# Per-buffer completion semaphores for the layer-norm stores, with the combine gathers counting on the row-gather semaphores

A Trainium2 kernel in raw Bass, reviewed for correctness before it was run.

## The reference

~~~python
import numpy as np
import jax
import jax.numpy as jnp
def _softmax(x, axis=-1):
    return jax.nn.softmax(x, axis=axis)
def _gelu(x):
    return jax.nn.gelu(x, approximate=True)
def _silu(x):
    return jax.nn.silu(x)
def _sigmoid(x):
    return jax.nn.sigmoid(x)
def _layernorm(x, axis=-1, eps=1e-05):
    m = jnp.mean(x, axis=axis, keepdims=True)
    v = jnp.var(x, axis=axis, keepdims=True)
    return (x - m) / jnp.sqrt(v + eps)
def _scatter_add(tgt, idx, src, axis=0):
    return tgt.at[idx].add(src)
def _segment_sum(src, seg, n):
    return jax.ops.segment_sum(src, seg, n)
kernel_name = 'mk_gnn_ffn_d1_gnn_r8_4796fd'
def setup_inputs(seed: int=0):
    np.random.seed(seed)
    _w = jnp.asarray
    def _rec_inputs():
        import jax
        import jax.numpy as jnp
        _gk = jax.random.key(seed)
        x = -8.776e-05 + 1 * jax.random.normal(jax.random.fold_in(_gk, 1), (6250, 512), jnp.float32)
        src = jax.random.randint(jax.random.fold_in(_gk, 2), (100000,), 0, 6250, jnp.int32)
        dst = jax.random.randint(jax.random.fold_in(_gk, 3), (100000,), 0, 6250, jnp.int32)
        _o = jnp.argsort(dst, stable=True)
        src = src[_o]
        dst = dst[_o]
        return (x, src, dst)
    x, src, dst = _rec_inputs()
    def _L0_gnn_setup():
        import jax, jax.numpy as jnp
        import numpy as np
        N, E, D = (1250, 20000, 512)
        def _sage_layer(h, src, dst, W_self, W_neigh, b, n_nodes):
            agg = jax.ops.segment_sum(h[src], dst, num_segments=n_nodes)
            deg = jax.ops.segment_sum(jnp.ones_like(dst, dtype=h.dtype), dst, num_segments=n_nodes)
            h_neigh = agg / jnp.maximum(deg, 1.0)[:, None]
            return jax.nn.relu(h @ W_self + h_neigh @ W_neigh + b)
        key = jax.random.key(seed)
        ks = jax.random.split(key, 8)
        scale = 1.0 / np.sqrt(D)
        return {'feats': jax.random.normal(ks[0], (N, D), dtype=jnp.float32), 'src': jax.random.randint(ks[1], (E,), 0, N, dtype=jnp.int32), 'dst': jax.random.randint(ks[2], (E,), 0, N, dtype=jnp.int32), 'W_self1': jax.random.normal(ks[3], (D, D), dtype=jnp.float32) * scale, 'W_neigh1': jax.random.normal(ks[4], (D, D), dtype=jnp.float32) * scale, 'b1': jnp.zeros((D,), dtype=jnp.float32), 'W_self2': jax.random.normal(ks[5], (D, D), dtype=jnp.float32) * scale, 'W_neigh2': jax.random.normal(ks[6], (D, D), dtype=jnp.float32) * scale, 'b2': jnp.zeros((D,), dtype=jnp.float32)}
    _L0_gnn_all = _L0_gnn_setup()
    _L0_gnn_in = {k: v for k, v in _L0_gnn_all.items() if k in ('W_self1', 'W_neigh1', 'b1', 'W_self2', 'W_neigh2', 'b2')}
    del _L0_gnn_all
    def _L0_ffn_setup():
        import jax, jax.numpy as jnp
        import numpy as np
        EPS = 1e-05
        TOP_K = 2
        def _moe_forward(x, Wg, W1, b1, W2, b2, gamma, beta):
            B, S, D = x.shape
            xf = x.reshape(-1, D)
            logits = xf @ Wg
            topv, topi = jax.lax.top_k(logits, TOP_K)
            gate_w = jax.nn.softmax(topv, axis=-1)
            h = jax.nn.relu(jnp.einsum('td,edh->teh', xf, W1) + b1[None])
            y = jnp.einsum('teh,ehd->ted', h, W2) + b2[None]
            mu = jnp.mean(y, axis=-1, keepdims=True)
            var = jnp.mean((y - mu) ** 2, axis=-1, keepdims=True)
            y = (y - mu) / jnp.sqrt(var + EPS) * gamma[None] + beta[None]
            y_sel = jnp.take_along_axis(y, topi[:, :, None], axis=1)
            out = jnp.sum(gate_w[:, :, None] * y_sel, axis=1)
            return out.reshape(B, S, D)
        key = jax.random.key(seed)
        ks = jax.random.split(key, 8)
        B, S, D, H, E = (4, 256, 512, 512, 8)
        sd = lambda fan_in: 1.0 / np.sqrt(fan_in)
        x = jax.random.normal(ks[0], (B, S, D), dtype=jnp.float32)
        Wg = jax.random.uniform(ks[1], (D, E), jnp.float32, -sd(D), sd(D))
        W1 = jax.random.uniform(ks[2], (E, D, H), jnp.float32, -sd(D), sd(D))
        b1 = jax.random.uniform(ks[3], (E, H), jnp.float32, -sd(D), sd(D))
        W2 = jax.random.uniform(ks[4], (E, H, D), jnp.float32, -sd(H), sd(H))
        b2 = jax.random.uniform(ks[5], (E, D), jnp.float32, -sd(H), sd(H))
        gamma = jnp.ones((E, D), jnp.float32)
        beta = jnp.zeros((E, D), jnp.float32)
        return {'x': x, 'Wg': Wg, 'W1': W1, 'b1': b1, 'W2': W2, 'b2': b2, 'gamma': gamma, 'beta': beta}
    _L0_ffn_all = _L0_ffn_setup()
    _L0_ffn_in = {k: v for k, v in _L0_ffn_all.items() if k in ('Wg', 'W1', 'b1', 'W2', 'b2', 'gamma', 'beta')}
    del _L0_ffn_all
    return {'x': x, 'src': src, 'dst': dst, 'L0_gnn_W_self1': _L0_gnn_in['W_self1'], 'L0_gnn_W_neigh1': _L0_gnn_in['W_neigh1'], 'L0_gnn_b1': _L0_gnn_in['b1'], 'L0_gnn_W_self2': _L0_gnn_in['W_self2'], 'L0_gnn_W_neigh2': _L0_gnn_in['W_neigh2'], 'L0_gnn_b2': _L0_gnn_in['b2'], 'L0_ffn_Wg': _L0_ffn_in['Wg'], 'L0_ffn_W1': _L0_ffn_in['W1'], 'L0_ffn_b1': _L0_ffn_in['b1'], 'L0_ffn_W2': _L0_ffn_in['W2'], 'L0_ffn_b2': _L0_ffn_in['b2'], 'L0_ffn_gamma': _L0_ffn_in['gamma'], 'L0_ffn_beta': _L0_ffn_in['beta']}
def reference(x, src, dst, L0_gnn_W_self1, L0_gnn_W_neigh1, L0_gnn_b1, L0_gnn_W_self2, L0_gnn_W_neigh2, L0_gnn_b2, L0_ffn_Wg, L0_ffn_W1, L0_ffn_b1, L0_ffn_W2, L0_ffn_b2, L0_ffn_gamma, L0_ffn_beta):
    import jax
    import jax.numpy as jnp
    def _L0_gnn_ref(feats, src, dst, W_self1, W_neigh1, b1, W_self2, W_neigh2, b2):
        import jax, jax.numpy as jnp
        import numpy as np
        N, E, D = (1250, 20000, 512)
        def _sage_layer(h, src, dst, W_self, W_neigh, b, n_nodes):
            agg = jax.ops.segment_sum(h[src], dst, num_segments=n_nodes)
            deg = jax.ops.segment_sum(jnp.ones_like(dst, dtype=h.dtype), dst, num_segments=n_nodes)
            h_neigh = agg / jnp.maximum(deg, 1.0)[:, None]
            return jax.nn.relu(h @ W_self + h_neigh @ W_neigh + b)
        n_nodes = feats.shape[0]
        h = _sage_layer(feats, src, dst, W_self1, W_neigh1, b1, n_nodes)
        h = _sage_layer(h, src, dst, W_self2, W_neigh2, b2, n_nodes)
        return h
    def _L0_ffn_ref(x, Wg, W1, b1, W2, b2, gamma, beta):
        import jax, jax.numpy as jnp
        import numpy as np
        EPS = 1e-05
        TOP_K = 2
        def _moe_forward(x, Wg, W1, b1, W2, b2, gamma, beta):
            B, S, D = x.shape
            xf = x.reshape(-1, D)
            logits = xf @ Wg
            topv, topi = jax.lax.top_k(logits, TOP_K)
            gate_w = jax.nn.softmax(topv, axis=-1)
            h = jax.nn.relu(jnp.einsum('td,edh->teh', xf, W1) + b1[None])
            y = jnp.einsum('teh,ehd->ted', h, W2) + b2[None]
            mu = jnp.mean(y, axis=-1, keepdims=True)
            var = jnp.mean((y - mu) ** 2, axis=-1, keepdims=True)
            y = (y - mu) / jnp.sqrt(var + EPS) * gamma[None] + beta[None]
            y_sel = jnp.take_along_axis(y, topi[:, :, None], axis=1)
            out = jnp.sum(gate_w[:, :, None] * y_sel, axis=1)
            return out.reshape(B, S, D)
        return _moe_forward(x, Wg, W1, b1, W2, b2, gamma, beta)
    x = x + _L0_gnn_ref(_layernorm(x, axis=-1), src, dst, L0_gnn_W_self1, L0_gnn_W_neigh1, L0_gnn_b1, L0_gnn_W_self2, L0_gnn_W_neigh2, L0_gnn_b2)
    x = x + _L0_ffn_ref(_layernorm(x, axis=-1)[None], L0_ffn_Wg, L0_ffn_W1, L0_ffn_b1, L0_ffn_W2, L0_ffn_b2, L0_ffn_gamma, L0_ffn_beta)[0]
    return x
_drawn_inputs = setup_inputs
def setup_inputs(seed=0):
    import zlib
    import numpy as np
    out = dict(_drawn_inputs(seed))
    spreads = {'L0_gnn_b1': (0.0, 0.1),
     'L0_gnn_b2': (0.0, 0.1),
     'L0_ffn_gamma': (1.0, 0.2),
     'L0_ffn_beta': (0.0, 0.1)}
    factors = {}
    for name, (base, spread) in spreads.items():
        noise = np.random.default_rng([zlib.crc32(name.encode()), seed]).standard_normal(out[name].shape)
        drawn = base * np.exp(spread * noise) if base else spread * noise
        out[name] = jnp.asarray(drawn.astype(out[name].dtype))
    for name, factor in factors.items():
        out[name] = (out[name] * factor).astype(out[name].dtype)
    return out
~~~

## The kernel before

This version failed with a semaphore race:

~~~text
SemaphoreRace: Activation (I-2335) waits for semaphore $112 s_xn >= 144, which can be met by SP (I-98) (incremented it to 144) and also by SP (I-103) (incremented it to 176): on hardware the wait may pass after either.
~~~

Parts that the change does not touch are left out, as marked.

~~~python
from contextlib import ExitStack
import numpy as np
import concourse.bass as bass
from concourse import mybir
F32 = mybir.dt.float32
F32R = mybir.dt.float32r
I32 = mybir.dt.int32
U32 = mybir.dt.uint32
ALU = mybir.AluOpType
ACT = mybir.ActivationFunctionType
AX = mybir.AxisListType
P = 128
N, D, E = 6250, 512, 100000
NE = 8
KC = D // P
NT = -(-N // P)
LAST = N - P
EPS = 1e-5
PACK = 1024
ST = 17
RING = 6
EB, EP = 7, 112
ET = EB * EP
ETP = ET + ST
FAR = 1.0e6
CHUNKS = {0: 6, 6: 6, 12: 5}
SELW = 3
LN_ROWS = 4
LN_CH = -(-N // (P * LN_ROWS))
LN_BUF = 4
LN_LEFT = N - (LN_CH - 1) * P * LN_ROWS
assert 0 < LN_LEFT <= P
WSPLIT_AT = (6, 10)
REGION = (NT + 1) * P
YT = 2 * NT + NE + 1
TQ = YT + 1
CB = 7
def start_of(g):
    return min(g * P, LAST)
def build(nc, x, src, dst, w_self1, w_neigh1, b1, w_self2, w_neigh2, b2, Wg, W1, eb1, W2, eb2, gamma, beta, out):
    xn_d = nc.dram_tensor("xn_scratch", (N, D), F32, kind="Internal").ap()
    h1_d = nc.dram_tensor("h1_scratch", (N, D), F32, kind="Internal").ap()
    x2_d = nc.dram_tensor("x2_scratch", (N, D), F32, kind="Internal").ap()
    disp_d = nc.dram_tensor("dispatch_scratch", (NE * REGION, D), F32, kind="Internal").ap()
    y_d = nc.dram_tensor("expert_out_scratch", (YT * P, D), F32, kind="Internal").ap()
    with ExitStack() as ctx:
        def sem(name):
            return ctx.enter_context(nc.semaphore(name))
        def sbc(c, name, shape, dt=F32):
            return c.enter_context(nc.sbuf_tensor(name, shape, dt))
# ... lines 51 to 93 left out
        with ExitStack() as c1:
            ln_in = [sbc(c1, f"ln_in{i}", [P, LN_ROWS, D]) for i in range(LN_BUF)]
            ln_out = [sbc(c1, f"ln_out{i}", [P, LN_ROWS, D]) for i in range(LN_BUF)]
            ln_bst = [sbc(c1, f"ln_bst{i}", [P, LN_ROWS, 6]) for i in range(2)]
            ln_mv = [sbc(c1, f"ln_mv{i}", [P, LN_ROWS, 2]) for i in range(2)]
# ... lines 99 to 177 left out
            m_mv = sbc(c3, "m_mv", [P, 2])
            m_std = sbc(c3, "m_std", [P, 1])
            m_r = sbc(c3, "m_r", [P, 1])
            m_b = sbc(c3, "m_b", [P, 1])
            gam = sbc(c3, "gam", [P, 2, D])
            bet = sbc(c3, "bet", [P, 2, D])
        with ExitStack() as c4:
            c_y = sbc(c4, "c_y", [P, CB, 2, D])
            c_x = sbc(c4, "c_x", [P, CB, D])
            c_t = sbc(c4, "c_t", [P, CB, D])
            c_idx = sbc(c4, "c_idx", [P, CB, 2], I32)
        ps = ctx.enter_context(nc.psum_tensor("ps", [P, 8, 512], F32))
        aT_p, sT_p, dense_p, xT_p = (ps[:, i, :] for i in range(2, 6))
        lg_p, pre_p = ps[:, 6, 0:NE], ps[:, 7, 0:2 * NE]
        def agg_of(g):
            return ps[:, g % 2, :] if isinstance(g, int) else \
                ps[:, bass.ds(g % 2, 1), :].rearrange("p a d -> p (a d)")
        def deg_of(g):
            return ps[:, 6 + g % 2, 0:2] if isinstance(g, int) else \
                ps[:, bass.ds(g % 2 + 6, 1), 0:2].rearrange("p a d -> p (a d)")
        mxT_p, mh_p, mhT_p, my_p = (ps[:, i, :] for i in range(4))
        s_const = sem("s_const")
        s_constv = sem("s_constv")
        s_ln_in = [sem(f"s_ln_in{i}") for i in range(LN_BUF)]
        s_ln_st = sem("s_ln_st")
        s_ln_mv = sem("s_ln_mv")
        s_ln_std = sem("s_ln_std")
        s_ln_r = sem("s_ln_r")
        s_ln_b = sem("s_ln_b")
        s_ln_out = sem("s_ln_out")
        s_xn = sem("s_xn")
        s_pad = sem("s_pad")
        s_edges = sem("s_edges")
        s_tab = sem("s_tab")
        s_tabT = sem("s_tabT")
        s_raw = sem("s_raw")
        s_brow = sem("s_brow")
        s_raw_p = sem("s_raw_p")
        s_brow_p = sem("s_brow_p")
        s_split = sem("s_split")
        s_wset = sem("s_wset")
        s_wg = sem("s_wg")
        s_whi = sem("s_whi")
        s_wlo = sem("s_wlo")
        s_passed = sem("s_passed")
        s_bset = sem("s_bset")
        s_bstep = sem("s_bstep")
        s_const2 = sem("s_const2")
        s_cv2 = sem("s_cv2")
        s_gate = sem("s_gate")
        s_place = sem("s_place")
        s_yzero = sem("s_yzero")
        names = ("iota idx idxx hi lo seg hix lox segx node rdeg0 rdeg evac aggT aggHi aggLo self selfT selfHi "
                 "selfLo selfUsed dense res store xt bst mv std rstd nmr xn2 xT xTc logit lg mx ix e01 mask pref "
                 "run prod pos posi scat").split()
        L = [{n: sem(f"s{l + 1}_{n}") for n in names if (n[:4] != "rdeg" if l else n not in
              ("xt bst mv std rstd nmr xn2 xT xTc logit lg mx ix e01 mask pref run prod pos "
               "posi scat").split())} for l in range(2)]
        s_rows = [sem(f"s_rows{k}") for k in range(ST)]
        L_rows = [s_rows + [sem(f"s{l + 1}_rows_loop")] for l in range(2)]
        s_cnt = sem("s_cnt")
        s_gexp = sem("s_gexp")
        s_zero = sem("s_zero")
        M = {n: sem(f"m_{n}") for n in ("x xT xHi xLo h relu hT hHi hLo y bst mv std r b norm gam out "
                                        "store aff").split()}
        s_cidx = sem("s_cidx")
        s_cy = [sem(f"s_cy{j}") for j in range(CB)]
        s_cx = sem("s_cx")
        s_ct = sem("s_ct")
        s_cacc = sem("s_cacc")
        s_out = sem("s_out")
        CONST, CONSTV = 18, 11
        TAB_DONE = 26
        CNT_DONE = 26
        block = ctx.enter_context(nc.Block())
        def value(eng, cell, top):
            return eng.value_load(cell, min_val=0, max_val=top)
        def all_tiles(eng):
            return eng.value_load(tab_tiles[0:1, NE:NE + 1], min_val=2 * NT, max_val=YT - 1)
        def last_but_one(eng):
            return eng.value_load(tab_end[0:1, 0:1], min_val=2 * NT - 2, max_val=YT - 3)
        def weights_hi(act, n, par):
            act.wait_ge(s_raw, n * 32 + 32)
            for m in range(2):
                act.activation(wts[par][:, m, 0], w_raw[:, m], ACT.Copy).then_inc(s_whi, 1)
        def weights_lo(dve, n, par):
            for m in range(2):
                dve.wait_ge(s_whi, n * 2 + m + 1)
                dve.tensor_tensor(wts[par][:, m, 1], w_raw[:, m], wts[par][:, m, 0].bitcast(F32),
                                  ALU.subtract).then_inc(s_wlo, 1)
        def ln_part(t, c):
            return t[:] if c < LN_CH - 1 else t[0:LN_LEFT, 0:1]
        def ln_rows(c):
            return range(LN_ROWS if c < LN_CH - 1 else 1)
        def biases(dve, n, par):
            dve.wait_ge(s_brow, n * 32 + 32)
            for m in range(2):
                at = (n - 2) * 8 + m * 4
                dve.tensor_copy(bias[par][:, m, :], bias_raw[:, m, :]).then_inc(s_bstep, 1)
                dve.wait_ge(s_bstep, at + 1)
                dve.tensor_scalar(bias_t[:], bias[par][:, m, :].bitcast(F32), rsel[:, 1:2], None,
                                  ALU.mult).then_inc(s_bstep, 1)
                dve.tensor_scalar(bias_u[:], bias_raw[:, m, :], rsel[:, 0:1], None, ALU.mult).then_inc(s_bstep, 1)
                dve.wait_ge(s_bstep, at + 3)
                dve.tensor_tensor(bias[par][:, m, :], bias_t[:], bias_u[:], ALU.add).then_inc(s_bstep, 1)
            dve.wait_ge(s_bstep, (n - 1) * 8)
            dve.sem_inc(s_wset, 1)
        def alone(eng, semaphore, v):
            eng.wait_ge(semaphore, v)
            eng.sem_inc(s_passed, 1)
        def within(v, top):
            return v if isinstance(v, int) else v.with_bounds(min_val=0, max_val=top)
        def layer(eng, step, hooks, table, opening=None, tail=None, loop_end=None):
            back = max([d for fs in hooks.values() for _, d in fs] + [0])
            def tile(g):
                def cell(t, i):
                    return t[0:1, i:i + 1] if isinstance(g, int) else t[0:1, bass.ds(i, 1)]
                packed = value(eng, cell(table, g if table is tab_tile else g + 1), ET * PACK + ET)
                t0, n = within(packed // PACK, ET), within(packed % PACK, ET)
                if opening:
                    opening(g, t0)
                for k in range(ST + 1):
                    for f, d in hooks.get(k, []):
                        if not isinstance(g, int) or g >= d:
                            f(g - d)
                    if k < ST:
                        step(k, g, None, t0 + k)
                with eng.If_lt(eng.to_reg(0), eng.to_reg(n)):
                    x0 = value(eng, cell(tab_extra, g), NT * ET)
                    x1 = value(eng, cell(tab_extra, g + 1), NT * ET)
                    with eng.Fori(x0, x1) as x:
                        step(ST, g, x, within(t0 + ST + (x - x0), ETP - 1))
                    if loop_end:
                        loop_end(x1)
                if tail:
                    tail(g)
            for g in range(back + 1):
                tile(g)
            with eng.Fori(back + 1, NT) as g:
                tile(g)
            for g in range(NT, NT + back):
                for k in sorted(hooks):
                    for f, d in hooks[k]:
                        if g - d < NT:
                            f(g - d)
        def ring(k):
            return k % RING if k < ST else RING - 1
        def free_at(g, k):
            if k == ST:
                return g * ST + (ST // RING * RING + RING)
            if k >= RING:
                return g * ST + (k + 1)
            return g * ST + (RING + min(k - (ST % RING - 1), 0))
        def rows_at(t, n):
            return t[start_of(n):start_of(n) + P, :] if isinstance(n, int) else t[bass.ds(n * P, P), :]
        @block.sync
        def _(sp):
            def chunk_of(t, c):
                r0 = c * P * LN_ROWS
                return t[r0:r0 + P * LN_ROWS, :].rearrange("(p j) d -> p j d", p=P) if c < LN_CH - 1 else \
                    t[r0:N, :].rearrange("(p j) d -> p j d", j=1)
            def load_chunk(c):
                sp.dma_start(ln_part(ln_in[c % LN_BUF], c), chunk_of(x, c)).then_inc(s_ln_in[c % LN_BUF], 16)
            def store_chunk(c):
                sp.wait_ge(s_ln_out, c + 1)
                sp.dma_start(chunk_of(xn_d, c), ln_part(ln_out[c % LN_BUF], c)).then_inc(s_xn, 16)
            def load_set(n, wa, wb, ba, bb):
                if not (isinstance(n, int) and n == 0):
                    sp.wait_ge(s_wset, n)
                sp.dma_start(w_raw[:, 0], wa.rearrange("(k p) n -> p k n", p=P)).then_inc(s_raw, 16)
                sp.dma_start(w_raw[:, 1], wb.rearrange("(k p) n -> p k n", p=P)).then_inc(s_raw, 16)
                for j, b in enumerate((ba, bb)):
                    sp.dma_start(bias_raw[:, j, :], b.to_broadcast([2, D])).then_inc(s_brow, 16)
            load_chunk(0)
            sp.wait_ge(s_pad, 2)
            full = (EB - 1) * EP * P
            tail_rows = (E - full) // P
            for j, lst in enumerate((src, dst)):
                sp.dma_start(ed_i[:, j, 0:EB - 1, :],
                             lst[0:full].rearrange("(b p e) -> p b e", p=EP, e=P)).then_inc(s_edges, 16)
                sp.dma_start(ed_i[0:tail_rows, j, EB - 1, :],
                             lst[full:full + tail_rows * P].rearrange("(p e) -> p e", e=P)).then_inc(s_edges, 16)
                sp.dma_start(ed_i[tail_rows:tail_rows + 1, j, EB - 1, 0:E - full - tail_rows * P],
                             lst[full + tail_rows * P:E].rearrange("(a e) -> a e", a=1)).then_inc(s_edges, 16)
            load_chunk(1)
            load_chunk(2)
            load_chunk(3)
            sp.dma_start(wg_s[:], Wg.rearrange("(k p) e -> p k e", p=P)).then_inc(s_wg, 16)
            brow = lambda b: b.rearrange("(a n) -> a n", a=1)
            for c in range(LN_CH):
                store_chunk(c)
                if c + LN_BUF < LN_CH:
                    load_chunk(c + LN_BUF)
                if c == 2:
                    load_set(0, w_neigh1, w_self1, brow(b1), brow(b1))
                if c == 7:
                    load_set(1, w_neigh2, w_self2, brow(b2), brow(b2))
            for l, own, res_d, res in ((0, xn_d, h1_d, h_t), (1, h1_d, x2_d, x2_t)):
                S = L[l]
                if l == 0:
                    sp.wait_ge(s_xn, 16 * LN_CH)
                    load_set(2, W1[0], W2[0], eb1[0:1], eb2[0:1])
                else:
                    load_set(3, W1[1], W2[1], eb1[1:2], eb2[1:2])
                    sp.wait_ge(L[0]["store"], 16 * NT)
                def load_tile(n):
                    if not (isinstance(n, int) and n == 0):
                        alone(sp, S["selfT"], n)
                        sp.wait_ge(S["self"], n * 16)
                    elif l == 1:
                        sp.wait_ge(L[0]["selfT"], NT)
                    sp.dma_start(self_t[:], rows_at(own, n)).then_inc(S["self"], 16)
                    if l == 1:
                        if not (isinstance(n, int) and n == 0):
                            sp.wait_ge(S["res"], n)
                            sp.wait_ge(S["xt"], n * 16)
                        sp.dma_start(x_t[:], rows_at(x, n)).then_inc(S["xt"], 16)
                def store_tile(n):
                    sp.wait_ge(S["res"], n + 1)
                    if isinstance(n, int):
                        sp.wait_ge(S["store"], 16 * n)
                    sp.dma_start(rows_at(res_d, n), res[:]).then_inc(S["store"], 16)
                load_tile(0)
                with sp.Fori(0, NT - 2) as n:
                    load_tile(n + 1)
                    store_tile(n)
                load_tile(NT - 1)
                sp.wait_ge(S["res"], NT - 1)
                sp.dma_start(res_d[(NT - 2) * P:(NT - 1) * P, :], res[:]).then_inc(S["store"], 16)
                store_tile(NT - 1)
            sp.wait_ge(L[1]["scat"], 32 * NT)
# ... lines 409 to 435 left out
            def combine_loads(a):
                for j in range(CB):
                    n = a * CB + j
                    if not (isinstance(a, int) and a == 0):
                        alone(sp, s_ct, n - CB + 1)
                    sp.dma_start(c_x[:, j, :], rows_at(x2_d, n)).then_inc(s_cx, 16)
            def combine_stores(a):
                for j in range(CB):
                    n = a * CB + j
                    sp.wait_ge(s_cacc, n + 1)
                    if isinstance(n, int) and n == NT - 1:
                        sp.wait_ge(s_out, 16 * n)
                    sp.dma_start(rows_at(out, n), c_t[:, j, :]).then_inc(s_out, 16)
            combine_loads(0)
            with sp.Fori(0, NT // CB - 2) as a:
                combine_stores(a)
                combine_loads(a + 1)
            combine_stores(NT // CB - 2)
            combine_loads(NT // CB - 1)
            combine_stores(NT // CB - 1)
            sp.wait_ge(s_out, 16 * NT)
        @block.gpsimd
        def _(pool):
# ... lines 459 to 490 left out
                    pool.wait_ge(s_raw, n * 32 + 32)
                    pool.wait_ge(s_brow, n * 32 + 32)
                else:
                    alone(pool, s_raw_p, (n - 3) * 32)
                    alone(pool, s_brow_p, (n - 3) * 32)
                base = (n if early else n - 2) * 10
                for m in range(2):
                    if early:
                        pool.wait_ge(s_wlo, n * 2 + m + 1)
                        pool.sem_inc(s_split, 2)
                    else:
                        pool.tensor_copy(wts[par][:, m, 0], w_raw[:, m]).then_inc(s_split, 1)
                        alone(pool, s_split, base + 5 * m + 1)
                        pool.tensor_tensor(wts[par][:, m, 1], w_raw[:, m], wts[par][:, m, 0].bitcast(F32),
                                           ALU.subtract).then_inc(s_split, 1)
                    pool.tensor_copy(bias[par][:, m, :], bias_raw[:, m, :]).then_inc(s_split, 1)
                    alone(pool, s_split, base + 5 * m + 3)
                    pool.tensor_scalar(bias_t[:], bias[par][:, m, :].bitcast(F32), rsel[:, 1:2], None,
                                       ALU.mult).then_inc(s_split, 1)
                    pool.tensor_scalar(bias_u[:], bias_raw[:, m, :], rsel[:, 0:1], None,
                                       ALU.mult).then_inc(s_split, 1)
                    alone(pool, s_split, base + 5 * m + 5)
                    pool.tensor_tensor(bias[par][:, m, :], bias_t[:], bias_u[:], ALU.add) \
                        .then_inc(s_wset if m else s_bset, 1)
                    if not m:
                        alone(pool, s_bset, n + 1 if early else n - 1)
            pool.wait_ge(s_constv, CONSTV)
            split_set(0, 0)
            split_set(1, 1)
            pool.wait_ge(s_tab, TAB_DONE)
            pool.wait_ge(s_ln_out, LN_CH)
            pool.iota(ebase_i[:], pattern=[[REGION, NE]], base=0, channel_multiplier=0).then_inc(s_const2, 1)
            pool.iota(ti_i[:], pattern=[[0, NE], [P, NT]], base=0, channel_multiplier=0).then_inc(s_const2, 1)
            pool.iota(tq_i[:], pattern=[[1, TQ]], base=0, channel_multiplier=0).then_inc(s_const2, 1)
            for l, rows_d in ((0, xn_d), (1, h1_d)):
                S = L[l]
                if l == 0:
                    pool.wait_ge(s_xn, 16 * LN_CH)
                else:
                    pool.wait_ge(L[0]["store"], 16 * NT)
                def gather(k, g, x, t):
                    if k in CHUNKS:
                        alone(pool, S["lo"], g * ST + (k + CHUNKS[k]))
                        alone(pool, S["idx"], g * len(CHUNKS) + (list(CHUNKS).index(k) + 1))
                    if k == ST:
                        alone(pool, S["lox"], x + 1)
                        pool.tensor_copy(idx[:, k:k + 1], srcT[:, bass.ds(t, 1)]).then_inc(S["idxx"], 1)
                        alone(pool, S["idxx"], x + 1)
                    pool.indirect_dma_start(
                        rows[:, k, :], None, rows_d,
                        bass.IndirectOffsetOnAxis(ap=idx[:, k:k + 1], axis=0)).then_inc(L_rows[l][k], 16)
                def scatter(n):
                    alone(pool, S["posi"], n + 1)
                    for j in range(2):
                        pool.indirect_dma_start(
                            disp_d, bass.IndirectOffsetOnAxis(ap=pos_now[:, j:j + 1], axis=0),
                            xn2_t[:], None) \
                            .then_inc(S["scat"], 16)
                layer(pool, gather, {5: [(scatter, 3)]} if l == 1 else {}, tab_tile)
            def load_expert(n, e, par):
                at = (lambda t: t[e:e + 1]) if isinstance(e, int) else (lambda t: t[bass.ds(e, 1)])
                for m, w in enumerate((W1, W2)):
                    pool.dma_start(w_raw[:, m], at(w).rearrange("a (k p) n -> p (a k) n", p=P)).then_inc(s_raw_p, 16)
                for m, b in enumerate((eb1, eb2)):
                    pool.dma_start(bias_raw[:, m, :], at(b).to_broadcast([2, D])).then_inc(s_brow_p, 16)
                affine(e, par)
            def affine(e, par):
                at = (lambda t: t[e:e + 1]) if isinstance(e, int) else (lambda t: t[bass.ds(e, 1)])
                for t, d in ((gam, gamma), (bet, beta)):
                    pool.dma_start(t[:, par], at(d).to_broadcast([P, D])).then_inc(M["aff"], 16)
            pool.wait_ge(s_cnt, CNT_DONE)
            pool.wait_ge(L[1]["evac"], NT)
            pool.wait_ge(L[1]["scat"], 32 * NT)
            affine(0, 0)
            affine(1, 1)
            qT = all_tiles(pool)
            with pool.Fori(qT, YT) as j:
                pool.dma_start(y_d[bass.ds(j * P, P), :], zrow[:]).then_inc(s_yzero, 16)
            rest = pool.value_load(tab_end[0:1, 1:2], min_val=1, max_val=YT - 2 * NT)
            alone(pool, s_yzero, rest * 16)
            pool.wait_ge(s_wset, 4)
            with pool.Fori(1, NE // 2) as e2:
                for par in range(2):
                    e = e2 * 2 + par
                    q = value(pool, tab_tiles[0:1, bass.ds(within(e - 1, NE), 1)], YT - 1)
                    alone(pool, M["y"], q + 1)
                    alone(pool, M["out"], q + 1)
                    load_expert(e + 2, e, par)
                    alone(pool, M["aff"], e * 32 + 32)
                    split_set(e + 2, par)
            qT = all_tiles(pool)
            alone(pool, M["store"], qT * 16)
            alone(pool, M["xLo"], qT + 1)
            pool.wait_ge(s_place, 4)
            def combine_gathers(a):
                for j in range(CB):
                    n = a * CB + j
                    if not (isinstance(a, int) and a == 0):
                        alone(pool, s_cacc, n - CB + 1)
                        alone(pool, s_cy[j], 32 * a)
                    pool.tensor_copy(c_idx[:, j, :], posi[:, n, :] if isinstance(n, int) else
                                     posi[:, bass.ds(n, 1), :].rearrange("p a j -> p (a j)")).then_inc(s_cidx, 1)
                    alone(pool, s_cidx, n + 1)
                    for i in range(2):
                        pool.indirect_dma_start(
                            c_y[:, j, i, :], None, y_d,
                            bass.IndirectOffsetOnAxis(ap=c_idx[:, j, i:i + 1], axis=0)).then_inc(s_cy[j], 16)
            combine_gathers(0)
            with pool.Fori(1, NT // CB) as a:
                combine_gathers(a)
        @block.scalar
        def _(act):
            act.wait_ge(s_const, CONST)
            def ln_sqrt(c):
                act.wait_ge(s_ln_mv, c + 1)
                pj = ln_part(ln_mv[c % 2], c)
                act.activation(ln_std[c % 2][0:pj.shape[0], 0:pj.shape[1]], pj[:, :, 1], ACT.Sqrt,
                               bias=eps_col[0:pj.shape[0], 0:1], scale=1.0).then_inc(s_ln_std, 1)
            def ln_norm(c):
                act.wait_ge(s_ln_b, c + 1)
                if c >= LN_BUF:
                    act.wait_ge(s_xn, 16 * (c - LN_BUF + 1))
                for j in ln_rows(c):
                    pn = slice(0, P if c < LN_CH - 1 else LN_LEFT)
                    i = act.activation(ln_out[c % LN_BUF][pn, j, :], ln_in[c % LN_BUF][pn, j, :], ACT.Identity,
                                       bias=ln_b[c % 2][pn, j:j + 1], scale=ln_r[c % 2][pn, j:j + 1])
                i.then_inc(s_ln_out, 1)
            ln_sqrt(0)
            for c in range(LN_CH):
                if c + 1 < LN_CH:
                    ln_sqrt(c + 1)
                ln_norm(c)
                if c in WSPLIT_AT:
                    weights_hi(act, WSPLIT_AT.index(c), WSPLIT_AT.index(c))
            act.wait_ge(s_tab, TAB_DONE)
            for l in range(2):
                S = L[l]
                act.wait_ge(s_ln_out, LN_CH)
                first = value(act, tab_next[0:1, 0:1], ET * PACK) // PACK
                act.activation(idx[:, 0:ST], srcT[:, bass.ds(within(first, ET), ST)],
                               ACT.Copy).then_inc(S["idx"], len(CHUNKS))
                if l == 1:
                    weights_hi(act, 2, 0)
                first_next = [None]
                def next_tile(g, t):
                    first_next[0] = t
                def half(k, g, x, t):
                    if k < ST:
                        act.wait_ge(L_rows[l][k], (g + (l * NT + 1)) * 16)
                        act.wait_ge(S["seg"], free_at(g, k))
                    else:
                        act.wait_ge(L_rows[l][k], x * 16 + 16)
                        act.wait_ge(S["seg"], free_at(g, k))
                        act.wait_ge(S["segx"], x + 1)
                    act.activation(r_hi[:, ring(k), :], rows[:, k, :], ACT.Copy) \
                        .then_inc(S["hi"] if k < ST else S["hix"], 1)
                    for a, w in CHUNKS.items():
                        if k == a + w - 1 and k < ST:
                            act.activation(idx[:, a:a + w], srcT[:, bass.ds(first_next[0] + a, w)],
                                           ACT.Copy).then_inc(S["idx"], 1)
                def loop_end(x1):
                    alone(act, S["segx"], x1 + 1)
                def evac(g):
                    act.wait_ge(S["node"], g + 1)
                    if l == 0:
                        act.wait_ge(S["rdeg"], g + 1)
                    act.wait_ge(S["aggT"], g)
                    act.activation(agg_s[:], agg_of(g), ACT.Identity,
# ... lines 659 to 734 left out
        def _(dve):
# ... lines 736 to 760 left out
            def ln_stats(c):
                dve.wait_ge(s_ln_in[c % LN_BUF], 16 * (c // LN_BUF + 1))
                pn = slice(0, P if c < LN_CH - 1 else LN_LEFT)
                for j in ln_rows(c):
                    i = dve.bn_stats(ln_bst[c % 2][pn, j, :], ln_in[c % LN_BUF][pn, j, :])
                i.then_inc(s_ln_st, 1)
                dve.wait_ge(s_ln_st, c + 1)
                if c >= 2:
                    dve.wait_ge(s_ln_out, c - 1)
                for j in ln_rows(c):
                    i = dve.bn_aggr(ln_mv[c % 2][pn, j, :], ln_bst[c % 2][pn, j, :])
                i.then_inc(s_ln_mv, 1)
            def ln_scale(c):
                dve.wait_ge(s_ln_std, c + 1)
                if c >= 2:
                    dve.wait_ge(s_ln_out, c - 1)
                std, r, b = (ln_part(t[c % 2], c) for t in (ln_std, ln_r, ln_b))
                dve.reciprocal(r, std).then_inc(s_ln_r, 1)
                dve.wait_ge(s_ln_r, c + 1)
                dve.scalar_tensor_tensor(out=b, in0=ln_part(ln_mv[c % 2], c)[:, :, 0], scalar=-1.0,
                                         in1=r, op0=ALU.mult, op1=ALU.mult).then_inc(s_ln_b, 1)
            def tables():
# ... lines 783 to 803 left out
                dve.wait_ge(s_tabT, 2)
                for j in range(2):
                    dstl = srcT if j == 0 else dstT
                    t(dve.tensor_copy(dstl[:, 0:4 * EP], ps[:, 2 * j, 0:4 * EP]), wait=False)
                    t(dve.tensor_copy(dstl[:, 4 * EP:ET], ps[:, 2 * j + 1, 0:3 * EP]), wait=False)
                dve.wait_ge(s_tabT, 3)
                t(dve.tensor_copy(tab_extra[:], ps[0:1, 5, 0:NT + 1]), wait=False)
                t(dve.tensor_copy(f_row[:], ps[0:1, 5, P:P + NT]), wait=False)
                t(dve.tensor_copy(n_row[:, 0:NT], ps[0:1, 5, 2 * P:2 * P + NT]))
                t(dve.scalar_tensor_tensor(out=tab_tile[:], in0=f_row[:], scalar=float(PACK), in1=n_row[:, 0:NT],
                                           op0=ALU.mult, op1=ALU.add), wait=False)
                t(dve.tensor_scalar(tab_next[:, 0:1], f_row[:, 0:1], float(PACK), None, ALU.mult), wait=False)
                t(dve.scalar_tensor_tensor(out=tab_next[:, 1:NT], in0=f_row[:, 1:NT], scalar=float(PACK),
                                           in1=n_row[:, 0:NT - 1], op0=ALU.mult, op1=ALU.add), wait=False)
                t(dve.tensor_copy(tab_next[:, NT:NT + 1], n_row[:, NT - 1:NT]))
                assert kt[0] == TAB_DONE
            ln_stats(0)
            for c in range(LN_CH):
                if c + 1 < LN_CH:
                    ln_stats(c + 1)
                ln_scale(c)
                if c == 1:
                    tables()
                if c == 4:
                    tables2()
                if c in WSPLIT_AT:
                    weights_lo(dve, WSPLIT_AT.index(c), WSPLIT_AT.index(c))
            dve.wait_ge(s_tab, TAB_DONE)
            for l in range(2):
                S = L[l]
                dve.wait_ge(s_ln_out, LN_CH)
                if l == 1:
                    weights_lo(dve, 2, 0)
                    dve.wait_ge(L[0]["dense"], NT)
                    biases(dve, 2, 0)
                    dve.wait_ge(L[0]["store"], 16 * NT)
                    dve.wait_ge(s_const2, 3)
                    dve.tensor_copy(ebase[:], ebase_i[:]).then_inc(s_cv2, 1)
                    dve.tensor_copy(ti[:], ti_i[:]).then_inc(s_cv2, 1)
                    dve.tensor_copy(tq[:], tq_i[:]).then_inc(s_cv2, 1)
                    dve.memset(zrow[:], 0.0).then_inc(s_cv2, 1)
                    dve.wait_ge(s_cv2, 1)
                    dve.tensor_copy(run[:], ebase[:]).then_inc(s_cv2, 1)
                    dve.wait_ge(s_cv2, 5)
                dve.sem_inc(S["lo"], ST)
                dve.sem_inc(S["lox"], 1)
                def of_tile(g):
                    return iota_g[:, g % 2, :] if isinstance(g, int) else \
                        iota_g[:, bass.ds(g % 2, 1), :].rearrange("p a j -> p (a j)")
                def tile_iota(g):
                    dve.tensor_scalar(of_tile(g), iota[:], start_col[:, g:g + 1] if isinstance(g, int) else
                                      start_col[:, bass.ds(g, 1)], None, ALU.add).then_inc(S["iota"], 1)
                def next_iota(g):
                    dve.wait_ge(S["lo"], g * ST + ST)
                    tile_iota(g + 1)
                def other_half(k, g, x, t):
                    if k % SELW == 0 or k == ST:
                        if k == 0:
                            dve.wait_ge(S["iota"], g + 1)
                        w = min(SELW, ST - k) if k < ST else 1
                        a = ring(k)
# ... lines 865 to 1048 left out
                if not isinstance(q, int) or q >= 1:
                    h_lo(q - 1)
                if not isinstance(q, int) or q >= 2:
                    m_scales(q - 2)
                    m_affine(q - 2, e)
                x_lo(q + 1)
            for q in range(3):
                tile_m(q)
            with dve.Fori(3, qT) as q:
                tile_m(q)
            qe = last_but_one(dve)
            for i in range(2):
                q = qe + i
                e = expert_before(q + 1)
                m_stats(q)
                if i == 0:
                    h_lo(qe + 1)
                m_scales(q)
                m_affine(q, e)
            dve.wait_ge(s_gexp, 1)
            dve.tensor_scalar(gate_d[:], gate_e[:], 1.0, None, ALU.add).then_inc(s_gate, 1)
            dve.wait_ge(s_gate, 1)
            dve.reciprocal(gate[:, 0, :], gate_d[:]).then_inc(s_gate, 1)
            dve.wait_ge(s_gate, 2)
            dve.tensor_tensor(gate[:, 1, :], gate_e[:], gate[:, 0, :], ALU.mult).then_inc(s_gate, 1)
            dve.wait_ge(s_gate, 3)
            def combine(a):
                for j in range(CB):
                    n = a * CB + j
                    w = [gate[:, i, n:n + 1] if isinstance(n, int) else gate[:, i, bass.ds(n, 1)] for i in range(2)]
                    dve.wait_ge(s_cy[j], 32 * a + 32)
                    if j == 0:
                        dve.wait_ge(s_cx, 16 * CB * a + 16 * CB)
                    if not (isinstance(a, int) and a == 0):
                        dve.wait_ge(s_out, 16 * (n - CB + 1))
                    dve.scalar_tensor_tensor(out=c_t[:, j, :], in0=c_y[:, j, 0, :], scalar=w[0],
                                             in1=c_x[:, j, :], op0=ALU.mult, op1=ALU.add).then_inc(s_ct, 1)
                    dve.wait_ge(s_ct, n + 1)
                    dve.scalar_tensor_tensor(out=c_t[:, j, :], in0=c_y[:, j, 1, :], scalar=w[1],
                                             in1=c_t[:, j, :], op0=ALU.mult, op1=ALU.add).then_inc(s_cacc, 1)
            combine(0)
            with dve.Fori(1, NT // CB) as a:
                combine(a)
        @block.tensor
        def _(pe):
            pe.wait_ge(s_const, CONST)
            pe.wait_ge(s_tab, 11)
            pe.transpose(ps[0:NT, 4, 0:EP], first_c[:], ident[0:EP, 0:EP])
            pe.transpose(ps[0:NT, 4, P:P + EP], end_c[:], ident[0:EP, 0:EP]).then_inc(s_tabT, 1)
            for j in range(2):
                for b in range(EB):
                    i = pe.transpose(ps[:, 2 * j + b // 4, (b % 4) * EP:(b % 4 + 1) * EP], ed_f[:, j, b, :],
                                     ident[0:EP, 0:EP])
            i.then_inc(s_tabT, 1)
            pe.wait_ge(s_tab, 15)
            pe.matmul(ps[0:1, 5, 0:NT + 1], n_g2[:, 0:1], upper[0:NT, 0:NT + 1], start=True, stop=True)
            pe.matmul(ps[0:1, 5, 2 * P:2 * P + NT], n_g2[:, 0:1], ident[0:NT, 0:NT], start=True, stop=True)
            pe.matmul(ps[0:1, 5, P:P + NT], first_g[:, 0:1], ident[0:NT, 0:NT], start=True, stop=True) \
                .then_inc(s_tabT, 1)
            def product(out_ap, w, lhs, chunks, stop):
                for k in chunks:
# ... lines 1110 to 1114 left out
            for l in range(2):
                S = L[l]
# ... lines 1117 to 1246 left out
_INS = ['x', 'src', 'dst', 'L0_gnn_W_self1', 'L0_gnn_W_neigh1', 'L0_gnn_b1', 'L0_gnn_W_self2', 'L0_gnn_W_neigh2',
        'L0_gnn_b2', 'L0_ffn_Wg', 'L0_ffn_W1', 'L0_ffn_b1', 'L0_ffn_W2', 'L0_ffn_b2', 'L0_ffn_gamma', 'L0_ffn_beta']
def kernel(**inputs):
# ... lines 1250 to 1253 left out
    for name in _INS:
        a = np.ascontiguousarray(inputs[name])
        arrays[f"in_{name}"] = a
        args.append(nc.dram_tensor(f"in_{name}", a.shape, mybir.dt.from_np(a.dtype), kind="ExternalInput").ap())
    args.append(nc.dram_tensor("out_0", (N, D), F32, kind="ExternalOutput").ap())
# ... lines 1259 to 1262 left out
~~~

## The change

The first-phase layer norm writes its normalised chunks to `xn_d` from four rotating buffers, and each buffer now gets its own store-completion semaphore, so a wait names exactly one outstanding store. SP, Pool, ACT and DVE wait for all of these stores with the helper `all_xn` before the GNN phase, because later tensors occupy the layer-norm buffers' space. To pay for the extra semaphores, the combine phase reuses the first `CB` row-gather semaphores, offset by `CY0`, the count that both GNN layers leave on them.

~~~diff
--- before.py
+++ after.py
@@ -204,9 +204,9 @@
         s_ln_std = sem("s_ln_std")
         s_ln_r = sem("s_ln_r")
         s_ln_b = sem("s_ln_b")
         s_ln_out = sem("s_ln_out")
-        s_xn = sem("s_xn")
+        s_xn = [sem(f"s_xn{i}") for i in range(LN_BUF)]
         s_pad = sem("s_pad")
         s_edges = sem("s_edges")
         s_tab = sem("s_tab")
         s_tabT = sem("s_tabT")
@@ -240,9 +240,9 @@
         s_zero = sem("s_zero")
         M = {n: sem(f"m_{n}") for n in ("x xT xHi xLo h relu hT hHi hLo y bst mv std r b norm gam out "
                                         "store aff").split()}
         s_cidx = sem("s_cidx")
-        s_cy = [sem(f"s_cy{j}") for j in range(CB)]
+        s_cy, CY0 = s_rows[0:CB], 2 * NT * 16
         s_cx = sem("s_cx")
         s_ct = sem("s_ct")
         s_cacc = sem("s_cacc")
         s_out = sem("s_out")
@@ -268,8 +268,11 @@
         def ln_part(t, c):
             return t[:] if c < LN_CH - 1 else t[0:LN_LEFT, 0:1]
         def ln_rows(c):
             return range(LN_ROWS if c < LN_CH - 1 else 1)
+        def all_xn(eng):
+            for i in range(LN_BUF):
+                eng.wait_ge(s_xn[i], 16 * len(range(i, LN_CH, LN_BUF)))
         def biases(dve, n, par):
             dve.wait_ge(s_brow, n * 32 + 32)
             for m in range(2):
                 at = (n - 2) * 8 + m * 4
@@ -339,9 +342,9 @@
             def load_chunk(c):
                 sp.dma_start(ln_part(ln_in[c % LN_BUF], c), chunk_of(x, c)).then_inc(s_ln_in[c % LN_BUF], 16)
             def store_chunk(c):
                 sp.wait_ge(s_ln_out, c + 1)
-                sp.dma_start(chunk_of(xn_d, c), ln_part(ln_out[c % LN_BUF], c)).then_inc(s_xn, 16)
+                sp.dma_start(chunk_of(xn_d, c), ln_part(ln_out[c % LN_BUF], c)).then_inc(s_xn[c % LN_BUF], 16)
             def load_set(n, wa, wb, ba, bb):
                 if not (isinstance(n, int) and n == 0):
                     sp.wait_ge(s_wset, n)
                 sp.dma_start(w_raw[:, 0], wa.rearrange("(k p) n -> p k n", p=P)).then_inc(s_raw, 16)
@@ -374,9 +377,9 @@
                     load_set(1, w_neigh2, w_self2, brow(b2), brow(b2))
             for l, own, res_d, res in ((0, xn_d, h1_d, h_t), (1, h1_d, x2_d, x2_t)):
                 S = L[l]
                 if l == 0:
-                    sp.wait_ge(s_xn, 16 * LN_CH)
+                    all_xn(sp)
                     load_set(2, W1[0], W2[0], eb1[0:1], eb2[0:1])
                 else:
                     load_set(3, W1[1], W2[1], eb1[1:2], eb2[1:2])
                     sp.wait_ge(L[0]["store"], 16 * NT)
@@ -517,17 +520,15 @@
             pool.wait_ge(s_constv, CONSTV)
             split_set(0, 0)
             split_set(1, 1)
             pool.wait_ge(s_tab, TAB_DONE)
-            pool.wait_ge(s_ln_out, LN_CH)
+            all_xn(pool)
             pool.iota(ebase_i[:], pattern=[[REGION, NE]], base=0, channel_multiplier=0).then_inc(s_const2, 1)
             pool.iota(ti_i[:], pattern=[[0, NE], [P, NT]], base=0, channel_multiplier=0).then_inc(s_const2, 1)
             pool.iota(tq_i[:], pattern=[[1, TQ]], base=0, channel_multiplier=0).then_inc(s_const2, 1)
             for l, rows_d in ((0, xn_d), (1, h1_d)):
                 S = L[l]
-                if l == 0:
-                    pool.wait_ge(s_xn, 16 * LN_CH)
-                else:
+                if l == 1:
                     pool.wait_ge(L[0]["store"], 16 * NT)
                 def gather(k, g, x, t):
                     if k in CHUNKS:
                         alone(pool, S["lo"], g * ST + (k + CHUNKS[k]))
@@ -586,9 +587,9 @@
                 for j in range(CB):
                     n = a * CB + j
                     if not (isinstance(a, int) and a == 0):
                         alone(pool, s_cacc, n - CB + 1)
-                        alone(pool, s_cy[j], 32 * a)
+                        alone(pool, s_cy[j], 32 * a + CY0)
                     pool.tensor_copy(c_idx[:, j, :], posi[:, n, :] if isinstance(n, int) else
                                      posi[:, bass.ds(n, 1), :].rearrange("p a j -> p (a j)")).then_inc(s_cidx, 1)
                     alone(pool, s_cidx, n + 1)
                     for i in range(2):
@@ -608,9 +609,9 @@
                                bias=eps_col[0:pj.shape[0], 0:1], scale=1.0).then_inc(s_ln_std, 1)
             def ln_norm(c):
                 act.wait_ge(s_ln_b, c + 1)
                 if c >= LN_BUF:
-                    act.wait_ge(s_xn, 16 * (c - LN_BUF + 1))
+                    act.wait_ge(s_xn[c % LN_BUF], 16 * (c // LN_BUF))
                 for j in ln_rows(c):
                     pn = slice(0, P if c < LN_CH - 1 else LN_LEFT)
                     i = act.activation(ln_out[c % LN_BUF][pn, j, :], ln_in[c % LN_BUF][pn, j, :], ACT.Identity,
                                        bias=ln_b[c % 2][pn, j:j + 1], scale=ln_r[c % 2][pn, j:j + 1])
@@ -624,9 +625,9 @@
                     weights_hi(act, WSPLIT_AT.index(c), WSPLIT_AT.index(c))
             act.wait_ge(s_tab, TAB_DONE)
             for l in range(2):
                 S = L[l]
-                act.wait_ge(s_ln_out, LN_CH)
+                all_xn(act)
                 first = value(act, tab_next[0:1, 0:1], ET * PACK) // PACK
                 act.activation(idx[:, 0:ST], srcT[:, bass.ds(within(first, ET), ST)],
                                ACT.Copy).then_inc(S["idx"], len(CHUNKS))
                 if l == 1:
@@ -830,9 +831,9 @@
                     weights_lo(dve, WSPLIT_AT.index(c), WSPLIT_AT.index(c))
             dve.wait_ge(s_tab, TAB_DONE)
             for l in range(2):
                 S = L[l]
-                dve.wait_ge(s_ln_out, LN_CH)
+                all_xn(dve)
                 if l == 1:
                     weights_lo(dve, 2, 0)
                     dve.wait_ge(L[0]["dense"], NT)
                     biases(dve, 2, 0)
@@ -1075,9 +1076,9 @@
             def combine(a):
                 for j in range(CB):
                     n = a * CB + j
                     w = [gate[:, i, n:n + 1] if isinstance(n, int) else gate[:, i, bass.ds(n, 1)] for i in range(2)]
-                    dve.wait_ge(s_cy[j], 32 * a + 32)
+                    dve.wait_ge(s_cy[j], 32 * a + (32 + CY0))
                     if j == 0:
                         dve.wait_ge(s_cx, 16 * CB * a + 16 * CB)
                     if not (isinstance(a, int) and a == 0):
                         dve.wait_ge(s_out, 16 * (n - CB + 1))
~~~

## The check

The check is the build for the chip, then a run in the instruction-level simulator with its race detector on. The run must end, and the outputs must be finite and agree with the reference within bounds. The ways it can end:

A. it passes
B. a data race: two accesses to the same memory (SBUF, PSUM or DRAM) that nothing orders, a PSUM bank conflict among them
C. a semaphore race: a wait that different increments can meet, or an increment or clear that is not ordered with a wait and can change what the wait sees
D. deadlock or hang: instructions wait on each other for ever, whether the build finds the cycle, the simulator stops, or the run times out
E. NaN or inf turns up in an output or on the way
F. wrong values: finite, but they differ from the reference by more than the check allows
G. a read of memory that was never written or still holds another tile's data, or an access out of bounds
H. the build refuses the kernel: no space, an operand or instruction that the hardware rules do not allow, or a check of the builder such as low-precision accumulation
I. the chip stops the program with an error

## The review, before the run

**Sizes.** N = 6250 gives `NT` = 49, `LN_CH` = 13 and `LN_LEFT` = 106. `CB` = 7, so combine runs 7 rounds.

**`s_xn[i]`, reuse of `ln_out`.**
- Store c increments `s_xn[c % 4]` after SP waits `s_ln_out >= c + 1`. `ln_norm(c)` increments `s_ln_out` only after its own wait `s_xn[c % LN_BUF] >= 16 * (c // LN_BUF)`.
- For c = 12 the wait is `s_xn[0] >= 48`, which is stores 0, 4 and 8. Store 12 needs `s_ln_out >= 13`, so it follows the wait.
- Each semaphore therefore has at most one store in flight, and a younger store can no longer stand in for an older one. The Trainium skill's DMA page asks for this: one semaphore per in-flight slot.

**`all_xn`.**
- Chunks per buffer are 4, 3, 3, 3, giving thresholds 64, 48, 48, 48. These are the full totals, so no later increment exists.
- For Pool, ACT and DVE this is stronger than the old `s_ln_out` wait. It also covers the DMA reads of `ln_out` before the space is written again.
- Store 12 follows `s_ln_out >= 13`, so ACT's and DVE's accesses to the layer-norm buffers are covered transitively.
- Repeating the call in layer 1 is harmless.

**Deadlock.**
- SP's stores depend on `s_ln_out` and, at c = 7, on `s_wset >= 1`.
- That comes from `split_set(0, 0)`, which Pool runs before `all_xn(pool)`. It needs `weights_lo` after chunk 6, whose inputs are already loaded.
- `load_set(2)` needs `s_wset >= 2`, also produced before Pool's new wait. No cycle.

**`s_cy` on `s_rows[0:7]`.**
- `gather` runs once per k < 17 per tile, 49 tiles in each of two layers. The total is 98 × 16 = 1568 = `CY0`. Extra edges use separate `rows_loop` semaphores, and the hook epilogue calls no `step`.
- ACT's last wait is (48 + 49 + 1) × 16 = 1568.
- Combine's first increment follows `pool.wait_ge(L[1]["evac"], NT)`. `evac(48)` needs the finished tile sum, so it follows ACT's last row waits.
- DVE waits 1600 in round 0 and 1792 in round 6; two gathers add 32 per round.
- Round a is issued only after Pool's `s_cy[j] >= 32 * a + CY0` and after `s_cacc`, which DVE raises after its own wait. The increments of different rounds stay ordered.

**Semaphore budget.** The visible list falls from 155 to 151. `s_xn` was number 112 in the old message and the thirteenth created, so numbering starts at 100 and the list still fits in 256. `s_rows` is defined before the alias.

**`s_out` in combine.**
- DVE waits `s_out >= 16 * (n - CB + 1)` with several stores sharing the semaphore, which resembles the old fault.
- Before this, at j = 0, DVE waits for all of round a's `c_x` loads. SP issued them after every store of round a − 1, and all are 128-partition DMAs on the same 16 rings.
- The DMA page says an engine's semaphore write lands after that engine's earlier writes, so those stores are already complete.
- This fits the old report: it hit the wait for chunk 12, whose 106-partition load uses two engines and orders nothing on the other fourteen. Earlier chunks have full-width loads behind the needed store.

**Other visible places.**
- `s_ln_in` is per buffer, and `s_cx` is bounded by `s_ct`.
- `S["store"]` is serialised around the overlapping last tile.
- Shapes, dtypes and numerics are unchanged.
- `xn_d` is fully written before any gather or self load.

**Least trust.** The MoE phase is mostly not shown, and the earlier run stopped in the layer norm. The store and `M["aff"]` waits there, or the reuse of space between `c3` and `c4`, could hold a similar race. An unshown use of `s_xn` as a single semaphore would break the build, though all visible users were converted.

Chances: A 0.68, B 0.09, C 0.10, D 0.03, E 0.01, F 0.04, G 0.02, H 0.02, I 0.01.

Forecast: A

## The result

The version passed the check.

## Why

**The reported race.** The earlier version failed at ACT's wait `s_xn >= 144`. That value is `16 * (c - LN_BUF + 1)` at c = 12, the ninth store, of chunk 8. All 13 stores raised one semaphore, so increments of a younger store could fill the count while chunk 8's store still read `ln_out[0]`.

Now the wait is `act.wait_ge(s_xn[c % LN_BUF], 16 * (c // LN_BUF))`. At c = 12 it asks 48 of `s_xn[0]`, which only stores 0, 4 and 8 can give. Store 12 also raises `s_xn[0]`, but SP issues it after `sp.wait_ge(s_ln_out, c + 1)`, and `ln_norm(12)` raises `s_ln_out` after its own wait. One store per semaphore is in flight.

The slip nearby is the `+ 1` form that `ln_stats` rightly uses for `s_ln_in`. Here c = 4 would then wait for store 4, which waits for `ln_norm(4)`: a hang (not run).

**The hand-over, `all_xn`.** `16 * len(range(i, LN_CH, LN_BUF))` gives 64, 48, 48, 48. These are full totals, so no other increments can meet them. A uniform 64 would hang on three semaphores, and a uniform 48 could let the GNN phase start before store 12 landed (neither run).

In the earlier version ACT and DVE waited only for `s_ln_out`, which says that the buffers were written, not that the stores had read them. Whether that would have been reported next is not settled, because the run stopped at the semaphore race. The addresses of later tensors are not printed either.

**The borrowed semaphores.** `s_cy, CY0 = s_rows[0:CB], 2 * NT * 16` needs an exact starting count. Each of the 17 row semaphores gets one gather per tile, 49 tiles, two layers: 98 × 16 = 1568 = `CY0`. Extra edges count on the separate `rows_loop` semaphores.

ACT's last wait on them is also 1568. Pool starts combining after `pool.wait_ge(L[1]["evac"], NT)`, which lies behind that wait. DVE then asks 1600 in round 0 and 1792 in round 6. Pool raises a semaphore again only after `alone(pool, s_cy[j], 32 * a + CY0)` and after `s_cacc`, which DVE raises behind its own wait.

Without the offset in DVE's wait, every threshold (32 to 224) would already be met and `c_y` could be read before the gathers landed (not run).

**The budget.** The printed list held 155 semaphores. With `s_xn` thirteenth and numbered 112, consecutive numbering starts at 100 and leaves 156 numbers up to 255. Three more for `s_xn` would make 158; dropping seven gives 151. That the alias was necessary rests on this numbering and was not run.

**`s_out`.** Several combine stores share it. DVE first waits at j = 0 for all of the round's `c_x` loads, which SP issues behind the previous round's stores over the same 16 engines. The pass agrees with this but does not prove that it is the detector's reason.

The same argument would explain why the report fell on c = 12: the load of chunk 12 has 106 partitions and uses two engines. That too is inference.

## On a chip

The Trainium skill's page "ScalarE: Activation LUTs" describes `Sqrt` as a fitted table with a loose error budget, so the layer-norm standard deviations may differ in the last bits on a chip. Nothing shown tells how closely the simulator follows that, nor whether its race detector models every completion order of the 16 DMA engines. No chip run is shown.

## The review in hindsight

The forecast was right. The deciding step was the count per buffer: at c = 12 the wait is "`s_xn[0] >= 48`, which is stores 0, 4 and 8", together with the observation that store 12 cannot be issued before that wait has passed. The same care closed the second risk, with 1568 worked out for `CY0` and ACT's last wait checked against the first combine increment.

Going back to the earlier report also helped. It asked why `s_out`, which shares one semaphore among several stores as `s_xn` did, should be treated differently, and found the `s_cx` wait in front of it.

One point stays open: "so those stores are already complete" follows from the ordering rule that the review cites, given that each of these 128-partition DMAs uses all 16 engines. That the detector credits ordering per engine is a separate assumption, which the pass does not test by itself. The budget paragraph stopped at "still fits in 256"; the same numbers show that three added semaphores without the alias would make 158 against 156.

## What to carry to other kernels

When stores from rotating buffers raise one shared semaphore and nothing else shows the older store complete, a younger store's increments can meet the wait for an older one, so give each buffer its own semaphore and recount every threshold, including the uneven last round. Before a phase that may use the same space again, wait for the full total of the stores that read it, not only for the engine that wrote it. When a semaphore is borrowed by a later phase, count its exact starting value over all trips and check that the last old wait comes before the first new increment.
